# A change to a kernel

A Trainium2 kernel in raw Bass for eight cores. Each change is traced through the code before it is run; then its result is given, and at the end why.

## The inputs

From the reference program:

~~~python
kernel_name = 'mk_sandwich_d1_jaxref_2048_acc702'
def setup_inputs(seed: int = 0):
    np.random.seed(seed)
    _w = jnp.asarray
    def _L0_attn_setup():
        import jax, jax.numpy as jnp
        import numpy as np
        B, L, C, K = (4, 1024, 32, 64)
        key = jax.random.key(seed)
        k1, k2, k3, k4, k5 = jax.random.split(key, 5)
        scale = 1.0 / np.sqrt(K)
        return {'x': jax.random.normal(k1, (B, L, C * K), dtype=jnp.float32), 'Wqkv': jax.random.normal(k2, (C, K, 3 * K), dtype=jnp.float32) * scale, 'bqkv': jax.random.normal(k3, (C, 3 * K), dtype=jnp.float32) * 0.02, 'Wout': jax.random.normal(k4, (K, K), dtype=jnp.float32) * scale, 'bout': jax.random.normal(k5, (K,), dtype=jnp.float32) * 0.02}
    _L0_attn_in = _L0_attn_setup()
    def _L0_ffn_setup():
        import jax, jax.numpy as jnp
        import numpy as np
        DIM_IN = 2048
        DIM_HIDDEN = 8192
        key = jax.random.key(seed)
        k_x, k_g, k_u, k_d = jax.random.split(key, 4)
        s_in = 1.0 / np.sqrt(DIM_IN)
        s_hid = 1.0 / np.sqrt(DIM_HIDDEN)
        x = jax.random.normal(k_x, (4, 2048, DIM_IN), dtype=jnp.float32)
        w_gate = jax.random.uniform(k_g, (DIM_HIDDEN, DIM_IN), jnp.float32, -s_in, s_in)
        w_up = jax.random.uniform(k_u, (DIM_HIDDEN, DIM_IN), jnp.float32, -s_in, s_in)
        w_down = jax.random.uniform(k_d, (DIM_IN, DIM_HIDDEN), jnp.float32, -s_hid, s_hid)
        return {'x': x, 'w_gate': w_gate, 'w_up': w_up, 'w_down': w_down}
    _L0_ffn_in = _L0_ffn_setup()
    _d = {
        "L0_attn_x": _L0_attn_in["x"],
        "L0_attn_Wqkv": _L0_attn_in["Wqkv"],
        "L0_attn_bqkv": _L0_attn_in["bqkv"],
        "L0_attn_Wout": _L0_attn_in["Wout"],
        "L0_attn_bout": _L0_attn_in["bout"],
        "L0_ffn_w_gate": _L0_ffn_in["w_gate"],
        "L0_ffn_w_up": _L0_ffn_in["w_up"],
        "L0_ffn_w_down": _L0_ffn_in["w_down"],
    }
    _x0 = _d["L0_attn_x"]
    _d["L0_attn_x"] = jax.random.normal(jax.random.fold_in(jax.random.key(seed), 1), (4, 4096, 2048), dtype=_x0.dtype)
    del _x0
    return _d
~~~

## The kernel

This version passes the check below. Parts that the changes do not touch are left out, as marked.

~~~python
import numpy as np
import concourse.bass as bass
import concourse.mybir as mybir
from concourse.bass_utils import run_bass_kernel_spmd
F32 = mybir.dt.float32
BF16 = mybir.dt.bfloat16
AF = mybir.ActivationFunctionType
ALU = mybir.AluOpType
NCORES = 8
D = 2048
HID = 8192
TOK = 2048
TS = 64
NS = TOK // TS
STEPS = 8
NG = NS * STEPS
W = 512
SPW = W // TS
NW = TOK // W
NHT = HID // 128
NFT = D // 128
# ... lines 22 to 55 stand in the diff
    prev = {}
    held = {}
    for g in range(NG):
# ... lines 59 to 87 stand in the diff
    wgT = nc.dram_tensor("wgH", [HID, D], F32, kind="ExternalInput").ap()
    wuT = nc.dram_tensor("wuH", [HID, D], F32, kind="ExternalInput").ap()
    wdT = nc.dram_tensor("wdH", [HID, D], F32, kind="ExternalInput").ap()
    wqkv_d = nc.dram_tensor("wqkv", [128, 48 * 128], F32, kind="ExternalInput").ap()
    wout_d = nc.dram_tensor("wout4", [128, 128], F32, kind="ExternalInput").ap()
    bias_d = nc.dram_tensor("bias8", [8, 1024], F32, kind="ExternalInput").ap()
    ind_d = nc.dram_tensor("ind", [24, W], F32, kind="ExternalInput").ap()
    ident_d = nc.dram_tensor("ident", [128, 128], F32, kind="ExternalInput").ap()
    bo_d = nc.dram_tensor("bo", [128, 1], F32, kind="ExternalInput").ap()
    wc = nc.dram_tensor("wc", [GRP * 128, PITCH], BF16, kind="Internal").ap()[:, 0:D]
    x2w = nc.dram_tensor("x2w", [NS * 128, NFT * TS], BF16, kind="Internal").ap()
    yT = nc.dram_tensor("yT", [D, TOK], F32, kind="ExternalOutput").ap()
    x2v = x2w.rearrange("(s p) c -> p s c", p=128)
    yTv = yT.rearrange("(f p) tok -> p f tok", p=128)
    A_ = nc.alloc_sbuf_tensor
    wqkv_sb = A_("wqkv_sb", [128, 48 * 128], BF16)
    wout_sb = A_("wout_sb", [128, 128], BF16)
    ones_sb = A_("ones_sb", [128, 128], BF16)
    ident_sb = A_("ident_sb", [128, 128], BF16)
    ind_sb = A_("ind_sb", [24, W], BF16)
    brow_sb = A_("brow_sb", [24, 1024], BF16)
    bo_sb = A_("bo_sb", [128, 1], F32)
    cst_sb = A_("cst_sb", [128, 2], F32)
    nc.const_aps.register(F32, EPS, cst_sb.ap()[:, 0:1])
    nc.const_aps.register(F32, 1.0, cst_sb.ap()[:, 1:2])
    w_sb = [A_(f"w_sb{i}", [128, 16 * 128], BF16) for i in range(RING)]
    xs_sb = A_("xs_sb", [128, (XR + 2) * NFT * TS], BF16)
    xn1_sb = [A_(f"xn1_sb{i}", [128, NFT * TS], BF16) for i in range(2)]
    kd_sb = [A_(f"kd_sb{i}", [128, 32 * TS], BF16) for i in range(2)]
    q_sb = [A_(f"q_sb{i}", [128, 16 * TS], BF16) for i in range(2)]
    v_sb = [A_(f"v_sb{i}", [128, 16 * TS], BF16) for i in range(2)]
    es_sb = [A_(f"es_sb{i}", [128, 2 * 32 * TS], BF16) for i in range(3)]
    zs_sb = A_("zs_sb", [128, 2 * 16 * TS], BF16)
# ... lines 121 to 130 stand in the diff
    m_sb = [A_(f"m_sb{i}", [128, W], BF16) for i in range(2)]
    sq4_sb = A_("sq4_sb", [128, W], BF16)
    mean4_sb = A_("mean4_sb", [128, W], F32)
    var4_sb = A_("var4_sb", [128, W], F32)
    a4_sb = A_("a4_sb", [128, W], BF16)
    b4_sb = A_("b4_sb", [128, W], BF16)
    P_ = nc.alloc_psum_tensor
    fps = [P_(f"fps{i}", [128, W], F32) for i in range(4)]
    cps = [P_(f"cps{i}", [128, W], F32) for i in range(2)]
    qps = P_("qps", [128, W], F32)
    sps = P_("sps", [128, W], F32)
    xs = xs_sb.ap().rearrange("p (r f t) -> p r f t", r=XR + 2, f=NFT)
    gated = gated_sb.ap()
    x2r = gated[:, 16 * W:32 * W]
# ... lines 145 to 150 stand in the diff
        return t.rearrange("p (j t) -> p j t", t=TS)
    def over_f(row, n=NFT):
        return row.unsqueeze(1).broadcast_to([128, n, row.shape[-1]])
    sem = {n: nc.alloc_semaphore(n) for n in (
        "wqkv_in", "wout_in", "ind_in", "ident_in", "bias_in", "bo_in", "brow_in", "x2r_in",
        "ffn_mm", "z_mm", "ctx_mm", "qkv_mm", "stat_mm", "y2stat_mm",
        "act_chain", "exp_done", "rz_done", "sig_done", "y2_done", "sq4_done", "qkv_out",
        "ao_done", "sq_done", "msq_done", "rstd_done", "mean4_done", "ex4_done", "rstd4_done",
        "const_done", "brow_done", "dve_chain", "s_done", "z_done", "u_done", "p_done", "pre_done",
        "t1_done", "gated_done", "var_done", "stat_free", "x2_done", "xn2_done", "xn1_done",
        "var4_done", "fin_done")}
    for i in range(4):
        sem[f"y_out{i}"] = nc.alloc_semaphore(f"y_out{i}")
    for i in range(XR):
        for n in ("x_in", "x2_out"):
# ... lines 166 to 174 stand in the diff
            src = wgT if i % 2 == 0 else wuT
            return src[(i // 2) * 128:(i // 2 + 1) * 128, :]
        dt, qr = divmod(i - GU, 4)
        r0 = (qr * 16 + dt) * 128
        return wdT[r0:r0 + 128, :]
    with nc.Block() as block:
        @block.gpsimd
        def _(p):
            def load_x(s):
                b = s % XR
                if s >= XR:
                    p.wait_ge(sem[f"x2_out{b}"], 16 * (s // XR))
                    p.wait_ge(sem["xn2_done"], s - XR + 1)
                p.dma_start(out=xs[:, b, :, :], in_=xH[s * 128:(s + 1) * 128, :]
# ... lines 189 to 194 left out
            for s in range(1, XR):
                load_x(s)
            for kind, n in pool_order():
# ... lines 198 to 223 stand in the diff
                            ).then_inc(sem[f"x2_out{c % XR}"], 16)
            def residual(w):
                for b in range(XR):
                    s.wait_ge(sem[f"x2_out{b}"], 16 * len(range(b, SPW * (w + 1), XR)))
                s.wait_ge(sem["ffn_mm"], GRP * (w + 1))
# ... lines 229 to 235 stand in the diff
            s.dma_start(out=gated[0:8, 0:2048].bitcast(F32), in_=bias_d).then_inc(sem["bias_in"], 16)
            s.dma_start(out=bo_sb.ap(), in_=bo_d).then_inc(sem["bo_in"], 16)
            s.wait_ge(sem["brow_done"], 1)
            for part in range(3):
                s.dma_start(out=brow_sb.ap()[8 * part:8 * part + 8, :],
                            in_=gated[0:8, (4 + part) * 1024:(5 + part) * 1024]
                            ).then_inc(sem["brow_in"], 16)
            for g in range(0, END + 6):
                c, k = divmod(g - 13, STEPS)
# ... lines 245 to 255 stand in the diff
                    residual(NW - 1)
            s.wait_ge(sem["bo_in"], 16)
# ... lines 258 to 264 stand in the diff
                s.wait_ge(sem[f"y_out{b}"], 16 * NW)
        @block.tensor
        def _(t):
# ... lines 268 to 274 stand in the diff
                    t.wait_ge(sem["t1_done" if i % 2 == 0 else "gated_done"], w * NHT + h - 1)
                elif w and i < 2:
                    t.wait_ge(sem["y2_done"], NDT * w - 1 + i)
                elif w:
                    t.wait_ge(sem["mean4_done" if i == 2 else "ex4_done"], w)
                elif i >= 2:
                    t.wait_ge(sem["rz_done"], G1)
                for ft in range(NFT):
                    mm = t.matmul(out=fps[(i + 2) % 4].ap(),
                                  lhsT=w_sb[n % RING].ap()[:, ft * 128:(ft + 1) * 128],
                                  rhs=xn2_sb[w % 2].ap()[:, ft * W:(ft + 1) * W],
                                  start=(ft == 0), stop=(ft == NFT - 1))
                mm.then_inc(sem["ffn_mm"], 1)
# ... lines 288 to 294 stand in the diff
                    t.wait_ge(sem["t1_done"], w * NHT + NHT - 1)
                elif qr == 0 and dt == 1:
                    t.wait_ge(sem["gated_done"], w * NHT + NHT - 1)
                elif qr == 0:
                    t.wait_ge(sem["y2_done"], w * NDT + dt - 1)
                for sh in range(16):
                    h = 16 * qr + sh
                    mm = t.matmul(out=fps[2 + dt % 2].ap(),
                                  lhsT=w_sb[n % RING].ap()[:, sh * 128:(sh + 1) * 128],
                                  rhs=gated[:, h * W:(h + 1) * W],
                                  start=(h == 0), stop=(h == NHT - 1))
                mm.then_inc(sem["ffn_mm"], 1)
            def y2_stats(w, dt):
# ... lines 308 to 312 left out
                t.matmul(out=fps[0].ap(), lhsT=ones_sb.ap(),
                         rhs=xn2_sb[w % 2].ap()[:, dt * W:(dt + 1) * W],
                         start=(dt == 0), stop=(dt == NDT - 1), skip_group_check=True)
                t.wait_ge(sem["sq4_done"], n + 1)
                t.matmul(out=fps[1].ap(), lhsT=ones_sb.ap(), rhs=sq4_sb.ap(),
                         start=(dt == 0), stop=(dt == NDT - 1), skip_group_check=True
                         ).then_inc(sem["y2stat_mm"], 1)
            def ffn(w, i):
                if i < GU:
                    gate_up(w, i)
                else:
                    down(w, i)
                if i == 0 and w:
                    y2_stats(w - 1, NDT - 1)
                if i >= GU + 5 and (i - GU - 5) % 4 == 0:
                    y2_stats(w, (i - GU - 5) // 4)
            def context(g):
                c, k = divmod(g, STEPS)
                if g == 0:
                    t.wait_ge(sem["wout_in"], 16)
                if k == 0 and c:
                    t.wait_ge(sem["ao_done"], c)
                if g < G1:
                    t.wait_ge(sem["p_done"], g + 1)
                else:
                    t.wait_ge(sem["pre_done"], g - G1 + 1)
                halves = (0, 1) if g < G1 else (0,)
                for b in (0, 1):
                    for j in halves:
                        for par in (0, 1):
                            mm = t.matmul(
                                out=jt(cps[b].ap()[64 * par:64 * par + 64, :]),
                                lhsT=wout_sb.ap()[:, 64 * par:64 * par + 64],
                                rhs=es4(g)[:, j, 16 * b + par:16 * b + 16:2, :],
                                start=(k == 0 and j == 0),
                                stop=(k == STEPS - 1 and j == halves[-1]),
                                tile_position=(0, 64 * par), skip_group_check=True)
                mm.then_inc(sem["ctx_mm"], 1)
            def sum_z(g):
# ... lines 352 to 356 left out
                for e in range(32):
                    mm = t.matmul(out=jt(fps[g % 2].ap()[:, 0:2 * TS]), lhsT=ident_sb.ap(),
                                  rhs=es4(g)[:, :, e, :], start=(e == 0), stop=(e == 31))
                mm.then_inc(sem["z_mm"], 1)
            def qkv(c, k):
# ... lines 362 to 370 left out
                x = jt(xn1_sb[c % 2].ap())
                t.matmul(out=qps.ap(), lhsT=brow_sb.ap()[:, k * 128:(k + 1) * 128], rhs=ind_sb.ap(),
                         start=True, stop=False, skip_group_check=True)
                for i in range(8):
                    out = qps.ap()[:, i * TS:(i + 1) * TS]
                    if k < 4:
                        cp, r0 = 8 * (k // 2) + i, 64 * (k % 2)
                        mm = t.matmul(out=out,
                                      lhsT=wqkv_sb.ap()[r0:r0 + 64, cp * 128:(cp + 1) * 128],
                                      rhs=x[r0:r0 + 64, cp, :], start=False, stop=(i == 7),
                                      tile_position=(r0, 0), skip_group_check=True)
                    else:
                        j = 8 * (k - 4) + i
                        mm = t.matmul(out=out, lhsT=wqkv_sb.ap()[:, (16 + j) * 128:(17 + j) * 128],
# ... lines 385 to 422 stand in the diff
        @block.scalar
        def _(a):
            chain = [0]
            def act(**kw):
                a.activation(**kw).then_inc(sem["act_chain"], 1)
                chain[0] += 1
                a.wait_ge(sem["act_chain"], chain[0])
            def silu(w, i):
                n = w * NHT + i // 2
                e1 = e1_sb.ap()
                a.wait_ge(sem["ffn_mm"], GRP * w + i + 1)
                if n:
                    a.wait_ge(sem["sig_done"], n)
                act(out=e1, in_=fps[(i + 2) % 4].ap(), func=AF.Exp, scale=-1.0)
                act(out=e1, in_=e1, func=AF.Ln, bias=1.0)
                if n >= 2:
                    a.wait_ge(sem["gated_done"], n - 1)
                a.activation(out=m_sb[n % 2].ap(), in_=e1, func=AF.Exp, scale=-1.0
                             ).then_inc(sem["sig_done"], 1)
            def y2_out(w, dt):
                n = w * NDT + dt
                y = xn2_sb[w % 2].ap()[:, dt * W:(dt + 1) * W]
                a.wait_ge(sem["ffn_mm"], GRP * w + GU + 4 * dt + 4)
# ... lines 446 to 450 left out
                a.activation(out=sq4_sb.ap(), in_=y, func=AF.Square).then_inc(sem["sq4_done"], 1)
            def ffn(w, i):
                if i < GU:
                    if i % 2 == 0:
                        silu(w, i)
                elif (i - GU) % 4 == 3:
                    y2_out(w, (i - GU) // 4)
# ... lines 458 to 464 stand in the diff
                             ).then_inc(sem["ex4_done"], 1)
            def rstd4(w):
                a.wait_ge(sem["var4_done"], w + 1)
# ... lines 468 to 486 stand in the diff
                elif ln == 2:
                    a.wait_ge(sem["x2_done"], c + 1)
                else:
                    a.wait_ge(sem["ao_done"], c + 1)
                if n:
                    a.wait_ge(sem["stat_mm"], n)
                a.activation(out=xs[:, SQ, :, :], in_=xs[:, r, :, :], func=AF.Square
                             ).then_inc(sem["sq_done"], 1)
            def attn_out(c):
                a.wait_ge(sem["ctx_mm"], STEPS * (c + 1))
                if c == 0:
                    a.wait_ge(sem["bo_in"], 16)
                else:
                    a.wait_ge(sem["x2_done"], c)
                a.activation(out=xs[:, AO, 0:8, :], in_=jt(cps[0].ap()), func=AF.Identity,
                             bias=bo_sb.ap()[:, 0:1])
                a.activation(out=xs[:, AO, 8:16, :], in_=jt(cps[1].ap()), func=AF.Identity,
                             bias=bo_sb.ap()[:, 0:1]).then_inc(sem["ao_done"], 1)
            def qkv_out(c, k):
                a.wait_ge(sem["qkv_mm"], 8 * c + k + 1)
                if k < 4:
                    dst = jt(kd_sb[c % 2].ap())[:, 16 * (k // 2) + k % 2:16 * (k // 2) + 16:2, :]
                elif k < 6:
                    dst = jt(q_sb[c % 2].ap()[:, (k - 4) * W:(k - 3) * W])
                else:
                    dst = jt(v_sb[c % 2].ap()[:, (k - 6) * W:(k - 5) * W])
                if c >= 2:
                    a.wait_ge(sem["u_done" if k >= 6 else "s_done"], STEPS * (c - 1))
                a.activation(out=dst, in_=jt(qps.ap()), func=AF.Copy).then_inc(sem["qkv_out"], 1)
            def inv_z(g):
                rz = rz_sb[g % 2].ap()
                if g < G1:
                    a.wait_ge(sem["z_mm"], g + 1)
                    z = fps[g % 2].ap()[:, 0:2 * TS]
                else:
                    a.wait_ge(sem["z_done"], g - G1 + 1)
                    z = zf_sb[g % 2].ap()
                if g >= 2:
                    a.wait_ge(sem["u_done"], g - 1)
                act(out=rz, in_=z, func=AF.Ln)
                a.activation(out=rz, in_=rz, func=AF.Exp, scale=-1.0).then_inc(sem["rz_done"], 1)
            def exp(g):
                es = es_bufs[es_buffer(g)]
                a.wait_ge(sem["s_done"], g + 1)
                a.activation(out=es, in_=es, func=AF.Exp, scale=0.125).then_inc(sem["exp_done"], 1)
            a.wait_ge(sem["const_done"], 2)
            for g in range(FIRST, END):
# ... lines 534 to 567 stand in the diff
                if 0 <= s + 1 < NS:
                    qkv_out(s + 1, k)
        @block.vector
        def _(v):
            chain = [0]
            def link(op):
                op.then_inc(sem["dve_chain"], 1)
                chain[0] += 1
            def linked():
                v.wait_ge(sem["dve_chain"], chain[0])
            def scores(g):
                c, k = divmod(g, STEPS)
                if k == 0:
                    v.wait_ge(sem["qkv_out"], 8 * c + 6)
                if prev_user[g] is not None:
                    v.wait_ge(sem["ctx_mm"], prev_user[g] + 1)
                q = jt(q_sb[c % 2].ap())[:, 2 * k:2 * k + 2, :]
                kd = jt(kd_sb[c % 2].ap())
                v.tensor_tensor(out=es4(g), in0=q.unsqueeze(2).broadcast_to([128, 2, 32, TS]),
                                in1=kd.unsqueeze(1).broadcast_to([128, 2, 32, TS]), op=ALU.mult
                                ).then_inc(sem["s_done"], 1)
# ... lines 589 to 601 left out
            def weigh(g):
                c, k = divmod(g, STEPS)
                es = es4(g)
                if k == 0:
                    v.wait_ge(sem["qkv_out"], 8 * c + 8)
                if g:
                    v.wait_ge(sem["p_done"], g)
                v.wait_ge(sem["rz_done"], g + 1)
                v.tensor_mul(out=u_sb.ap(), in0=v_sb[c % 2].ap()[:, 2 * k * TS:(2 * k + 2) * TS],
                             in1=rz_sb[g % 2].ap()).then_inc(sem["u_done"], 1)
                v.wait_ge(sem["u_done"], g + 1)
                u = jt(u_sb.ap()).unsqueeze(2).broadcast_to([128, 2, 32, TS])
                v.tensor_tensor(out=es, in0=es, in1=u, op=ALU.mult).then_inc(sem["p_done"], 1)
                if g < G1:
                    return
                v.wait_ge(sem["p_done"], g + 1)
                v.tensor_add(out=es[:, 0, :, :], in0=es[:, 0, :, :], in1=es[:, 1, :, :]
                             ).then_inc(sem["pre_done"], 1)
# ... lines 620 to 624 left out
            def up_half(w, i):
# ... lines 626 to 628 left out
                v.wait_ge(sem["ffn_mm"], GRP * w + i + 1)
                if w and h >= 32:
                    v.wait_ge(sem[f"y_out{(h - 32) // 8}"], 16 * w)
                if w == 0 and h < 16:
# ... lines 633 to 670 stand in the diff
                    v.tensor_add(out=x, in0=x, in1=dst).then_inc(sem["x2_done"], 1)
                elif ln == 2:
# ... lines 673 to 678 stand in the diff
                link(v.tensor_mul(out=t, in0=mean4_sb.ap(), in1=mean4_sb.ap()))
                v.wait_ge(sem["ex4_done"], w + 1)
                linked()
# ... lines 682 to 702 stand in the diff
            v.memset(cst_sb.ap()[:, 1:2], 1.0).then_inc(sem["const_done"], 1)
            b8 = gated[0:8, 0:2048].bitcast(F32)
            rest = gated[0:8, 2048:4096].bitcast(F32)
            part = [gated[0:8, (4 + i) * 1024:(5 + i) * 1024] for i in range(3)]
            v.wait_ge(sem["bias_in"], 16)
            link(v.tensor_copy(out=part[0], in_=b8))
            linked()
            link(v.tensor_sub(out=rest, in0=b8, in1=part[0]))
            linked()
            link(v.tensor_copy(out=part[1], in_=rest))
            linked()
            link(v.tensor_sub(out=rest, in0=rest, in1=part[1]))
# ... lines 715 to 749 stand in the diff
def _host_inputs(L0_attn_x, L0_attn_Wqkv, L0_attn_bqkv, L0_attn_Wout,
                 L0_attn_bout, L0_ffn_w_gate, L0_ffn_w_up, L0_ffn_w_down):
    xt = np.asarray(L0_attn_x, dtype=np.float32).reshape(-1, D)
# ... lines 753 to 793 left out
    for i in range(NCORES):
        xs = xt[i * TOK:(i + 1) * TOK]
# ... lines 796 to 814 left out
~~~

## The check

Each version is built for the chip and then run in the instruction-level simulator with its race detector on. The run must end, and the outputs must be finite and agree with the reference within bounds. A version can fail by a data race, a semaphore race, a deadlock, NaN or inf, wrong values, a read of memory that it has not written, or a refusal by the build. The simulator fills memory that was never written with NaN and refuses most reads of bytes that still belong to an earlier tile. The race detector takes semaphore waits and drains, with what follows from them, as order. Queue order serves between TensorE's matmuls and transposes, except in the row-tile case below; on another engine it does not order a compute instruction's write after an earlier compute instruction's read, whatever the distance. It also counts as data races, when nothing orders them, two engines on one PSUM bank and 32-partition quadrant, reads included; two matmuls from different row tiles of one tiling mode into one bank and quadrant; and two Pool instructions in which different Q7 cores both read or both write the same 16 partitions, the cores being counted from each operand's start partition. A wait on an engine's compute instruction covers its earlier compute instructions. Most reads of SBUF or PSUM bytes last written under another tensor's name are refused, padding included.

## Change 1, to the kernel above

~~~diff
--- before.py
+++ after.py
@@ -22,34 +22,38 @@
 NDT = D // 128
 EPS = 1e-5
 INV = 1.0 / D
-G0 = 70
+G0 = 71
 GRP = 192
 GU = 2 * NHT
 WSLOTS = GRP // 3
+GU_SLOTS = 39
 FIRST = -2 * STEPS
-END = G0 + NW * WSLOTS + 7
+END = G0 + NW * WSLOTS + 13
 RING = 5
 CAST_SEMS = 4
 XR = 5
 AO = XR
 SQ = XR + 1
 PITCH = D + 64
-LNK = {3: 2, 2: 4, 1: 6}
 G1 = G0 - 1
 G2 = (G1 + 3) // 4 * 4
+PRECAST = 127
+UNSTORED = 40
 def window_slot(g):
     if g < G0 or g >= G0 + NW * WSLOTS:
         return None, None
     return (g - G0) // WSLOTS, (g - G0) % WSLOTS
+def first_group(m):
+    if m <= GU_SLOTS:
+        return m * GU // GU_SLOTS
+    return GU + (m - GU_SLOTS) * (GRP - GU) // (WSLOTS - GU_SLOTS)
 def groups_of(g):
     w, m = window_slot(g)
-    return [] if w is None else [(p, w, 3 * m + p) for p in range(3)]
+    return [] if w is None else [(i - first_group(m), w, i) for i in range(first_group(m), first_group(m + 1))]
 def weighed_in(g):
     return g + 2 if g < G1 else g + 1
-def context_in(g):
-    return g + 3 if g < G1 else g + 2
 def steps_in(slot_of, g):
-    return [n for n in (g - 3, g - 2, g - 1) if 0 <= n < NG and slot_of(n) == g]
+    return [n for n in (g - 2, g - 1) if 0 <= n < NG and slot_of(n) == g]
 def es_buffer(g):
     return g % 4 if g < G2 else (g - G2) % 3
 def es_users():
@@ -59,29 +63,53 @@
         prev[g] = held.get(es_buffer(g))
         held[es_buffer(g)] = g
     return prev
-def ln_subchunk(ln, s):
-    c = s + 2 if ln == 1 else s - 1
-    return c if 0 <= c < NS else None
-def stat_uses():
-    n = {}
-    for g in range(FIRST, END):
-        s, k = divmod(g, STEPS)
-        for ln in (3, 2, 1):
-            c = ln_subchunk(ln, s)
-            if k == LNK[ln] and c is not None:
-                n[ln, c] = len(n)
-    return n
-def casts_before(s):
-    return 29 + 10.5 * (s - 5) if s <= 11 else 108 + 13.8 * (s - 12)
+def parts_of(kind, c):
+    if kind == "B":
+        return [(2, c, 0)]
+    return [(ln, d, at) for ln, d, at in ((1, c + 3, 0), (3, c, 1)) if 0 <= d < NS]
+def columns_of(kind, c):
+    at = [p[2] for p in parts_of(kind, c)]
+    return at[0], at[-1] + 1
+def stat_order():
+    phase = {}
+    part = {}
+    for c in range(-3, NS):
+        for kind in ("A", "B"):
+            if kind == "A" or c >= 0:
+                phase[kind, c] = len(phase)
+                for ln, d, _ in parts_of(kind, c):
+                    part[ln, d] = len(part)
+    return phase, part
+def subchunk(g, k):
+    s, at = divmod(g, STEPS)
+    return s - 1 if at == k and s - 1 >= -3 and s - 1 < NS else None
+def direct(w, i):
+    return i >= PRECAST if w == 0 else w == 1 and i >= GRP - UNSTORED
+def stored(w, i):
+    return direct(w, i) and (w == 1 or i < GRP - UNSTORED)
+def casts_into(n):
+    return sum(direct(*divmod(t, GRP)) for t in range(n % RING, n + 1, RING))
+def arrival(n):
+    b = n % RING
+    if direct(*divmod(n, GRP)):
+        return f"w_cast{b}", 16 * casts_into(n)
+    return f"w_in{b}", 16 * (n // RING + 1 - casts_into(n))
+def store_count(n):
+    return sum(stored(*divmod(t, GRP)) for t in range(n % RING, n, RING))
 def pool_order():
-    out = []
-    nxt = XR
-    for n in range(GRP):
-        while nxt < NS and n >= casts_before(nxt):
-            out.append(("x", nxt))
-            nxt += 1
-        out.append(("w", n))
-    return out + [("x", s) for s in range(nxt, NS)]
+    order = []
+    for s in range(XR, NS):
+        order.append((8 * s - 22, "x", s))
+    for n in range(PRECAST):
+        order.append((n / 1.1 - 10 if n < 90 else G0 + 2 + (n - 90) / 1.6, "cast", n))
+    for g in range(G0, G0 + 2 * WSLOTS):
+        for _, w, i in groups_of(g):
+            if direct(w, i):
+                order.append((g - 1, "direct", GRP * w + i))
+    casts = max(t for t, kind, _ in order if kind == "cast")
+    loads = min(t for t, kind, _ in order if kind == "direct")
+    assert casts <= loads, (casts, loads)
+    return [(kind, n) for _, kind, n in sorted(order)]
 def build_program():
     nc = bass.Bass("TRN2", target_bir_lowering=False)
     xH = nc.dram_tensor("xH", [NS * 128, NFT * TS], F32, kind="ExternalInput").ap()
@@ -121,10 +149,10 @@
     zf_sb = [A_(f"zf_sb{i}", [128, 2 * TS], BF16) for i in range(2)]
     rz_sb = [A_(f"rz_sb{i}", [128, 2 * TS], BF16) for i in range(2)]
     u_sb = A_("u_sb", [128, 2 * TS], BF16)
-    msq_sb = A_("msq_sb", [128, TS], F32)
-    var_sb = A_("var_sb", [128, TS], F32)
-    a_sb = A_("a_sb", [128, TS], BF16)
-    b_sb = A_("b_sb", [128, TS], BF16)
+    msq_sb = A_("msq_sb", [128, 2 * TS], F32)
+    var_sb = A_("var_sb", [128, 2 * TS], F32)
+    a_sb = A_("a_sb", [128, 2 * TS], BF16)
+    b_sb = A_("b_sb", [128, 2 * TS], BF16)
     xn2_sb = [A_(f"xn2_sb{i}", [128, NFT * W], BF16) for i in range(2)]
     gated_sb = A_("gated_sb", [128, NHT * W], BF16)
     e1_sb = A_("e1_sb", [128, W], F32)
@@ -145,6 +173,7 @@
     x2rv = x2r.rearrange("p (s f t) -> p f s t", s=SPW, f=NFT)
     stage = gated[:, 32 * W:64 * W].bitcast(F32)
     es_bufs = [b.ap() for b in es_sb] + [gated[:, 56 * W:64 * W]]
+    sums = sps.ap()[:, 0:4 * TS].rearrange("p (l a t) -> p l a t", l=2, a=2)
     def es4(g):
         return es_bufs[es_buffer(g)].rearrange("p (j e t) -> p j e t", j=2, e=32)
     def jt(t):
@@ -166,9 +195,11 @@
             sem[f"{n}{i}"] = nc.alloc_semaphore(f"{n}{i}")
     for i in range(RING):
         sem[f"w_in{i}"] = nc.alloc_semaphore(f"w_in{i}")
+        sem[f"w_cast{i}"] = nc.alloc_semaphore(f"w_cast{i}")
+        sem[f"w_out{i}"] = nc.alloc_semaphore(f"w_out{i}")
     for i in range(CAST_SEMS):
         sem[f"cast{i}"] = nc.alloc_semaphore(f"cast{i}")
-    use = stat_uses()
+    phase, part = stat_order()
     prev_user = es_users()
     def w_source(i):
         if i < GU:
@@ -198,26 +229,48 @@
                 if kind == "x":
                     load_x(n)
                     continue
+                if kind == "direct":
+                    b = n % RING
+                    p.wait_ge(sem["ffn_mm"], n - RING + 1)
+                    if store_count(n):
+                        p.wait_ge(sem[f"w_out{b}"], 16 * store_count(n))
+                    p.dma_start(out=w_sb[b].ap(), in_=w_source(n % GRP)).then_inc(sem[f"w_cast{b}"], 16)
+                    continue
                 b = n % CAST_SEMS
                 if n >= CAST_SEMS:
                     p.wait_ge(sem[f"cast{b}"], 16 * (n // CAST_SEMS))
                 p.dma_start(out=wc[n * 128:(n + 1) * 128, :], in_=w_source(n)
                             ).then_inc(sem[f"cast{b}"], 16)
             for b in range(CAST_SEMS):
-                p.wait_ge(sem[f"cast{b}"], 16 * (GRP // CAST_SEMS))
+                p.wait_ge(sem[f"cast{b}"], 16 * len(range(b, PRECAST, CAST_SEMS)))
             for b in range(XR):
                 p.wait_ge(sem[f"x_in{b}"], 16 * len(range(b, NS, XR)))
+            for b in range(RING):
+                last = GRP * NW - 1 - (GRP * NW - 1 - b) % RING
+                p.wait_ge(sem[f"w_cast{b}"], 16 * casts_into(last))
         @block.sync
         def _(s):
             def load_w(n):
                 b = n % RING
-                i = n % GRP
+                w, i = divmod(n, GRP)
                 if n >= RING:
                     s.wait_ge(sem["ffn_mm"], n - RING + 1)
-                if n < GRP:
+                if store_count(n):
+                    s.wait_ge(sem[f"w_out{b}"], 16 * store_count(n))
+                if w == 0:
                     s.wait_ge(sem[f"cast{i % CAST_SEMS}"], 16 * (i // CAST_SEMS + 1))
+                elif w == 1 and stored(0, i):
+                    s.wait_ge(sem[f"w_out{i % RING}"], 16 * (store_count(i) + 1))
+                elif w == 2 and stored(1, i):
+                    s.wait_ge(sem[f"w_out{(GRP + i) % RING}"], 16 * (store_count(GRP + i) + 1))
                 s.dma_start(out=w_sb[b].ap(), in_=wc[i * 128:(i + 1) * 128, :]
                             ).then_inc(sem[f"w_in{b}"], 16)
+            def store_w(n):
+                b = n % RING
+                i = n % GRP
+                s.wait_ge(sem[f"w_cast{b}"], 16 * casts_into(n))
+                s.dma_start(out=wc[i * 128:(i + 1) * 128, :], in_=w_sb[b].ap()
+                            ).then_inc(sem[f"w_out{b}"], 16)
             def spill(c):
                 s.wait_ge(sem["x2_done"], c + 1)
                 s.dma_start(out=x2v[:, c, :], in_=xs[:, c % XR, :, :]
@@ -229,7 +282,7 @@
                 s.dma_start(out=x2r.rearrange("p (s c) -> p s c", s=SPW),
                             in_=x2v[:, SPW * w:SPW * (w + 1), :]).then_inc(sem["x2r_in"], 16)
             def store(w, b):
-                s.wait_ge(sem["fin_done"], 4 * w + b + 1)
+                s.wait_ge(sem["fin_done"], 8 * w + 2 * b + 2)
                 s.dma_start(out=yTv[:, 4 * b:4 * b + 4, w * W:(w + 1) * W],
                             in_=stage[:, b * 4 * W:(b + 1) * 4 * W]
                             .rearrange("p (f t) -> p f t", f=4)).then_inc(sem[f"y_out{b}"], 16)
@@ -245,11 +298,14 @@
                 if k == 0 and 0 <= c < NS:
                     spill(c)
                 w, m = divmod(g - G0, WSLOTS)
-                if 1 <= w <= NW and 5 <= m <= 8:
-                    store(w - 1, m - 5)
+                if 1 <= w <= NW and m in (5, 7, 9, 11):
+                    store(w - 1, (m - 5) // 2)
                 for _, ww, i in groups_of(g + 2):
                     n = GRP * ww + i
-                    load_w(n)
+                    if not direct(ww, i):
+                        load_w(n)
+                    if n >= 3 and stored(*divmod(n - 3, GRP)):
+                        store_w(n - 3)
                     if ww >= 1 and i == RING - 1:
                         residual(ww - 1)
                 if g == G0 + NW * WSLOTS:
@@ -258,7 +314,9 @@
             s.wait_ge(sem["brow_in"], 48)
             s.wait_ge(sem["x2r_in"], 16 * NW)
             for b in range(RING):
-                s.wait_ge(sem[f"w_in{b}"], 16 * len(range(b, GRP * NW, RING)))
+                last = GRP * NW - 1 - (GRP * NW - 1 - b) % RING
+                s.wait_ge(sem[f"w_in{b}"], 16 * (last // RING + 1 - casts_into(last)))
+                s.wait_ge(sem[f"w_out{b}"], 16 * store_count(GRP * NW + (b - GRP * NW) % RING))
             for b in range(XR):
                 s.wait_ge(sem[f"x2_out{b}"], 16 * len(range(b, NS, XR)))
             for b in range(4):
@@ -268,7 +326,8 @@
             def gate_up(w, i):
                 n = GRP * w + i
                 h = i // 2
-                t.wait_ge(sem[f"w_in{n % RING}"], 16 * (n // RING + 1))
+                loaded, count = arrival(n)
+                t.wait_ge(sem[loaded], count)
                 if i == 0:
                     t.wait_ge(sem["xn2_done"], SPW * (w + 1))
                 if i >= 4:
@@ -288,7 +347,8 @@
             def down(w, i):
                 n = GRP * w + i
                 dt, qr = divmod(i - GU, 4)
-                t.wait_ge(sem[f"w_in{n % RING}"], 16 * (n // RING + 1))
+                loaded, count = arrival(n)
+                t.wait_ge(sem[loaded], count)
                 if dt == 0:
                     t.wait_ge(sem["gated_done"], w * NHT + 16 * (qr + 1))
                 if qr == 0 and dt == 0:
@@ -385,38 +445,41 @@
                                       rhs=x[:, j % 16, :], start=False, stop=(i == 7),
                                       skip_group_check=True)
                 mm.then_inc(sem["qkv_mm"], 1)
-            def stats(ln, c):
-                n = use[ln, c]
-                r = AO if ln == 3 else c % XR
-                if n:
-                    t.wait_ge(sem["stat_free"], n)
-                t.wait_ge(sem["sq_done"], n + 1)
+            def stats(kind, c, ln, d, at):
+                if at == columns_of(kind, c)[0] and phase[kind, c]:
+                    t.wait_ge(sem["stat_free"], phase[kind, c])
+                t.wait_ge(sem["sq_done"], part[ln, d] + 1)
+                r = AO if ln == 3 else d % XR
                 for ft in range(NFT):
-                    mm = t.matmul(out=sps.ap()[:, 0:2 * TS].rearrange("p (a t) -> p a t", a=2),
+                    mm = t.matmul(out=sps.ap()[:, 2 * TS * at:2 * TS * (at + 1)]
+                                  .rearrange("p (a t) -> p a t", a=2),
                                   lhsT=ones_sb.ap(), rhs=xs[:, r:SQ + 1:SQ - r, ft, :],
-                                  start=(ft == 0), stop=(ft == NFT - 1))
+                                  start=(ft == 0), stop=(ft == NFT - 1), skip_group_check=True)
                 mm.then_inc(sem["stat_mm"], 1)
+            def stats_in(g):
+                for kind, ln, k in (("A", 1, 1), ("A", 3, 2), ("B", 2, 5)):
+                    c = subchunk(g, k)
+                    if c is not None and (kind, c) in phase:
+                        for l, d, at in parts_of(kind, c):
+                            if l == ln:
+                                stats(kind, c, l, d, at)
             t.wait_ge(sem["const_done"], 1)
             for g in range(FIRST, END):
                 s, k = divmod(g, STEPS)
+                if g - 1 >= G1 and 0 <= g - 2 < NG:
+                    context(g - 2)
                 for p, w, i in groups_of(g):
                     if p == 0:
                         ffn(w, i)
-                for n in steps_in(context_in, g):
-                    context(n)
+                stats_in(g)
                 if 0 <= g - 1 < G1:
                     sum_z(g - 1)
+                if g - 1 < G1 and 0 <= g - 2:
+                    context(g - 2)
                 if 0 <= s + 1 < NS:
                     qkv(s + 1, k)
                 for p, w, i in groups_of(g):
-                    if p == 1:
-                        ffn(w, i)
-                for ln in (3, 2, 1):
-                    c = ln_subchunk(ln, s)
-                    if k == LNK[ln] and c is not None:
-                        stats(ln, c)
-                for p, w, i in groups_of(g):
-                    if p == 2:
+                    if p >= 1:
                         ffn(w, i)
                 if g == G0 + NW * WSLOTS:
                     y2_stats(NW - 1, NDT - 1)
@@ -458,7 +521,7 @@
             def moments4(w):
                 a.wait_ge(sem["y2stat_mm"], NDT * (w + 1))
                 if w:
-                    a.wait_ge(sem["fin_done"], 4 * w)
+                    a.wait_ge(sem["fin_done"], 8 * w)
                 a.activation(out=mean4_sb.ap(), in_=fps[0].ap(), func=AF.Copy, scale=INV
                              ).then_inc(sem["mean4_done"], 1)
                 a.activation(out=var4_sb.ap(), in_=fps[1].ap(), func=AF.Copy, scale=INV
@@ -468,19 +531,23 @@
                 act(out=var4_sb.ap(), in_=var4_sb.ap(), func=AF.Ln, bias=EPS)
                 a.activation(out=a4_sb.ap(), in_=var4_sb.ap(), func=AF.Exp, scale=-0.5
                              ).then_inc(sem["rstd4_done"], 1)
-            def mean_sq(ln, c):
-                n = use[ln, c]
-                a.wait_ge(sem["stat_mm"], n + 1)
-                a.activation(out=msq_sb.ap(), in_=sps.ap()[:, 0:TS], func=AF.Square, scale=INV
-                             ).then_inc(sem["msq_done"], 1)
-            def rstd(ln, c):
-                n = use[ln, c]
-                a.wait_ge(sem["var_done"], n + 1)
-                act(out=var_sb.ap(), in_=var_sb.ap(), func=AF.Ln, bias=EPS)
-                a.activation(out=a_sb.ap(), in_=var_sb.ap(), func=AF.Exp, scale=-0.5
+            def columns(tile, kind, c):
+                lo, hi = columns_of(kind, c)
+                return tile.ap()[:, lo * TS:hi * TS]
+            def mean_sq(kind, c):
+                lo, hi = columns_of(kind, c)
+                ln, d, _ = parts_of(kind, c)[-1]
+                a.wait_ge(sem["stat_mm"], part[ln, d] + 1)
+                a.activation(out=jt(columns(msq_sb, kind, c)), in_=sums[:, lo:hi, 0, :], func=AF.Square,
+                             scale=INV).then_inc(sem["msq_done"], 1)
+            def rstd(kind, c):
+                a.wait_ge(sem["var_done"], phase[kind, c] + 1)
+                var = columns(var_sb, kind, c)
+                act(out=var, in_=var, func=AF.Ln, bias=EPS)
+                a.activation(out=columns(a_sb, kind, c), in_=var, func=AF.Exp, scale=-0.5
                              ).then_inc(sem["rstd_done"], 1)
             def squares(ln, c):
-                n = use[ln, c]
+                n = part[ln, c]
                 r = AO if ln == 3 else c % XR
                 if ln == 1:
                     a.wait_ge(sem[f"x_in{r}"], 16 * (c // XR + 1))
@@ -534,34 +601,35 @@
                 s, k = divmod(g, STEPS)
                 w, m = divmod(g - G0, WSLOTS)
                 for p, ww, i in groups_of(g - 1):
-                    if p == 2:
+                    if p >= 2:
                         ffn(ww, i)
-                for ln in (2, 1):
-                    c = ln_subchunk(ln, s)
-                    if k == LNK[ln] and c is not None:
-                        squares(ln, c)
-                for ln in (3, 2, 1):
-                    c = ln_subchunk(ln, s)
-                    if k == LNK[ln] + 1 and c is not None:
-                        mean_sq(ln, c)
-                if G1 <= g - 1 < NG:
-                    inv_z(g - 1)
                 if 0 <= g < NG:
                     exp(g)
-                if 0 <= g - 1 < G1:
+                if 0 <= g - 1 < NG:
                     inv_z(g - 1)
-                for ln in (3, 2, 1):
-                    c = ln_subchunk(ln, s)
-                    if k == LNK[ln] + 1 and c is not None:
-                        rstd(ln, c)
+                c = subchunk(g, 1)
+                if c is not None and c >= 0:
+                    attn_out(c)
+                for kind, k1, k2 in (("A", 2, 3), ("B", 5, 6)):
+                    c = subchunk(g, k1)
+                    if c is not None and (kind, c) in phase:
+                        mean_sq(kind, c)
+                    c = subchunk(g, k2)
+                    if c is not None and (kind, c) in phase:
+                        rstd(kind, c)
                 if 1 <= w <= NW and m == 0:
                     moments4(w - 1)
                 if 1 <= w <= NW and m == 1:
                     rstd4(w - 1)
-                c = ln_subchunk(3, s)
-                if k == 1 and c is not None:
-                    attn_out(c)
+                c = subchunk(g, 0)
+                if c is not None and c + 3 < NS:
+                    squares(1, c + 3)
+                c = subchunk(g, 1)
+                if c is not None and c >= 0:
                     squares(3, c)
+                c = subchunk(g, 4)
+                if c is not None and c >= 0:
+                    squares(2, c)
                 for p, ww, i in groups_of(g):
                     if p < 2:
                         ffn(ww, i)
@@ -633,38 +701,38 @@
                     v.wait_ge(sem["brow_in"], 48)
                 v.tensor_mul(out=gated[:, h * W:(h + 1) * W], in0=m_sb[n % 2].ap(),
                              in1=fps[(i + 2) % 4].ap()).then_inc(sem["gated_done"], 1)
-            def variance(ln, c):
-                n = use[ln, c]
-                v.wait_ge(sem["msq_done"], n + 1)
-                v.scalar_tensor_tensor(out=var_sb.ap(), in0=sps.ap()[:, TS:2 * TS], scalar=INV,
-                                       in1=msq_sb.ap(), op0=ALU.mult, op1=ALU.subtract
-                                       ).then_inc(sem["var_done"], 1)
-            def shift(ln, c):
-                n = use[ln, c]
-                v.wait_ge(sem["rstd_done"], n + 1)
-                v.scalar_tensor_tensor(out=b_sb.ap(), in0=sps.ap()[:, 0:TS], scalar=INV,
-                                       in1=a_sb.ap(), op0=ALU.mult, op1=ALU.mult
-                                       ).then_inc(sem["stat_free"], 1)
-            def normalise(ln, c):
-                n = use[ln, c]
-                shift(ln, c)
-                x = xs[:, c % XR, :, :]
+            def variance(kind, c):
+                lo, hi = columns_of(kind, c)
+                v.wait_ge(sem["msq_done"], phase[kind, c] + 1)
+                v.scalar_tensor_tensor(out=jt(var_sb.ap()[:, lo * TS:hi * TS]), in0=sums[:, lo:hi, 1, :],
+                                       scalar=INV, in1=jt(msq_sb.ap()[:, lo * TS:hi * TS]),
+                                       op0=ALU.mult, op1=ALU.subtract).then_inc(sem["var_done"], 1)
+            def shift(kind, c):
+                lo, hi = columns_of(kind, c)
+                v.wait_ge(sem["rstd_done"], phase[kind, c] + 1)
+                v.scalar_tensor_tensor(out=jt(b_sb.ap()[:, lo * TS:hi * TS]), in0=sums[:, lo:hi, 0, :],
+                                       scalar=INV, in1=jt(a_sb.ap()[:, lo * TS:hi * TS]),
+                                       op0=ALU.mult, op1=ALU.mult).then_inc(sem["stat_free"], 1)
+            def normalise(kind, c, ln, d, at):
+                scale = a_sb.ap()[:, at * TS:(at + 1) * TS]
+                offset = b_sb.ap()[:, at * TS:(at + 1) * TS]
+                x = xs[:, d % XR, :, :]
                 if ln == 3:
                     src = dst = xs[:, AO, :, :]
                 elif ln == 2:
                     src = x
-                    o = (c % SPW) * TS
-                    dst = xn2_sb[c // SPW % 2].ap().rearrange("p (f t) -> p f t", f=NFT
+                    o = (d % SPW) * TS
+                    dst = xn2_sb[d // SPW % 2].ap().rearrange("p (f t) -> p f t", f=NFT
                                                               )[:, :, o:o + TS]
                 else:
                     src = x
-                    dst = jt(xn1_sb[c % 2].ap())
-                    if c >= 2:
-                        v.wait_ge(sem["qkv_mm"], 8 * (c - 1))
-                link(v.tensor_tensor(out=dst, in0=src, in1=over_f(a_sb.ap()), op=ALU.mult))
-                v.wait_ge(sem["stat_free"], n + 1)
+                    dst = jt(xn1_sb[d % 2].ap())
+                    if d >= 2:
+                        v.wait_ge(sem["qkv_mm"], 8 * (d - 1))
+                link(v.tensor_tensor(out=dst, in0=src, in1=over_f(scale), op=ALU.mult))
+                v.wait_ge(sem["stat_free"], phase[kind, c] + 1)
                 linked()
-                op = v.tensor_tensor(out=dst, in0=dst, in1=over_f(b_sb.ap()), op=ALU.subtract)
+                op = v.tensor_tensor(out=dst, in0=dst, in1=over_f(offset), op=ALU.subtract)
                 if ln == 3:
                     link(op)
                     linked()
@@ -673,6 +741,21 @@
                     op.then_inc(sem["xn2_done"], 1)
                 else:
                     op.then_inc(sem["xn1_done"], 1)
+            def normalise_in(g):
+                for kind, k in (("A", 2), ("B", 5)):
+                    c = subchunk(g, k)
+                    if c is not None and (kind, c) in phase:
+                        variance(kind, c)
+                for kind, k in (("A", 3), ("B", 6)):
+                    c = subchunk(g, k)
+                    if c is not None and (kind, c) in phase:
+                        shift(kind, c)
+                for kind, ln, k in (("A", 3, 3), ("A", 1, 4), ("B", 2, 6)):
+                    c = subchunk(g, k)
+                    if c is not None and (kind, c) in phase:
+                        for l, d, at in parts_of(kind, c):
+                            if l == ln:
+                                normalise(kind, c, l, d, at)
             def variance4(w):
                 t = e4
                 v.wait_ge(sem["mean4_done"], w + 1)
@@ -682,21 +765,21 @@
                 v.tensor_sub(out=var4_sb.ap(), in0=var4_sb.ap(), in1=t
                              ).then_inc(sem["var4_done"], 1)
             def finish(w, b):
-                y = xn2_sb[w % 2].ap()[:, b * 4 * W:(b + 1) * 4 * W]
-                y3 = y.rearrange("p (f t) -> p f t", f=4)
+                y = xn2_sb[w % 2].ap()[:, b * 2 * W:(b + 1) * 2 * W]
+                y3 = y.rearrange("p (f t) -> p f t", f=2)
                 if b == 0:
                     v.wait_ge(sem["rstd4_done"], w + 1)
                     link(v.tensor_mul(out=b4_sb.ap(), in0=mean4_sb.ap(), in1=a4_sb.ap()))
-                link(v.tensor_tensor(out=y3, in0=y3, in1=over_f(a4_sb.ap(), 4), op=ALU.mult))
+                link(v.tensor_tensor(out=y3, in0=y3, in1=over_f(a4_sb.ap(), 2), op=ALU.mult))
                 linked()
-                link(v.tensor_tensor(out=y3, in0=y3, in1=over_f(b4_sb.ap(), 4), op=ALU.subtract))
+                link(v.tensor_tensor(out=y3, in0=y3, in1=over_f(b4_sb.ap(), 2), op=ALU.subtract))
                 linked()
                 v.wait_ge(sem["x2r_in"], 16 * (w + 1))
                 v.tensor_tensor(
-                    out=stage[:, b * 4 * W:(b + 1) * 4 * W]
-                    .rearrange("p (f s t) -> p f s t", f=4, s=SPW),
-                    in0=y.rearrange("p (f s t) -> p f s t", f=4, s=SPW),
-                    in1=x2rv[:, 4 * b:4 * b + 4, :, :], op=ALU.add).then_inc(sem["fin_done"], 1)
+                    out=stage[:, b * 2 * W:(b + 1) * 2 * W]
+                    .rearrange("p (f s t) -> p f s t", f=2, s=SPW),
+                    in0=y.rearrange("p (f s t) -> p f s t", f=2, s=SPW),
+                    in1=x2rv[:, 2 * b:2 * b + 2, :, :], op=ALU.add).then_inc(sem["fin_done"], 1)
             e4 = stage[:, 0:W]
             v.memset(ones_sb.ap(), 1.0).then_inc(sem["const_done"], 1)
             v.memset(cst_sb.ap()[:, 0:1], EPS)
@@ -715,35 +798,29 @@
             linked()
             v.tensor_copy(out=part[2], in_=rest).then_inc(sem["brow_done"], 1)
             for g in range(FIRST, END):
-                s, k = divmod(g, STEPS)
                 w, m = divmod(g - G0, WSLOTS)
                 if G1 <= g - 1 < NG:
                     sum_z(g - 1)
-                if 0 <= g < NG:
-                    scores(g)
-                for ln in (3, 2, 1):
-                    c = ln_subchunk(ln, s)
-                    if k == LNK[ln] + 1 and c is not None:
-                        variance(ln, c)
-                if 1 <= w <= NW and m == 1:
-                    variance4(w - 1)
                 for p, ww, i in groups_of(g - 1):
                     if i < GU and i % 2 == 1 and p >= 1:
                         up_half(ww, i)
-                    elif i < GU and i % 2 == 0 and p == 2:
+                    elif i < GU and i % 2 == 0 and p >= 2:
                         gate_half(ww, i)
-                for n in steps_in(weighed_in, g):
-                    weigh(n)
+                if 1 <= w <= NW and m == 1:
+                    variance4(w - 1)
+                if 0 <= g - 2 < G1:
+                    weigh(g - 2)
+                if 0 <= g + 1 < NG:
+                    scores(g + 1)
+                if G1 <= g - 1 < NG:
+                    weigh(g - 1)
                 for p, ww, i in groups_of(g):
                     if i < GU and i % 2 == 1 and p == 0:
                         up_half(ww, i)
                     elif i < GU and i % 2 == 0 and p < 2:
                         gate_half(ww, i)
-                for ln in (3, 2, 1):
-                    c = ln_subchunk(ln, s)
-                    if k == LNK[ln] + 1 and c is not None:
-                        normalise(ln, c)
-                if 1 <= w <= NW and 2 <= m <= 5:
+                normalise_in(g)
+                if 1 <= w <= NW and 2 <= m <= 9:
                     finish(w - 1, m - 2)
     return nc
 _PROG = [None]
~~~

### Trace

1. The diff, in its order.
- Constants: `G0` 71, so `G1` 70 and `G2` 72. `GU_SLOTS = 39` gives 3 or 4 groups in a gate/up slot and 2 or 3 in a down slot. `END` grows by 6 beyond the shift. `PRECAST`, `UNSTORED`.
- Layer-norm statistics: phases "A" (ln 1 and ln 3 together, `sps` columns 0:128 and 128:256) and "B" (ln 2); `msq_sb`, `var_sb`, `a_sb`, `b_sb` double.
- Pool: pre-casts, then "direct" loads into `w_sb` on `w_cast{b}`.
- Sync: `store_w` to `wc` on `w_out{b}`; output stores at m = 5, 7, 9, 11.
- Tensor: `arrival`, `stats_in`, context at g-2. Scalar and Vector: reordered loops; `scores(g + 1)`.
- `finish`: eight pieces of 2*W in slots m = 2..9, formerly four in m = 2..5.

2. Group maps. `first_group(38)` = 124, `first_group(39)` = 128, `first_group(64)` = 128 + 25*64/25 = 192. All 192 groups are covered. In `pool_order` the last pre-cast n = 126 has key 73 + 36/1.6 = 95.5. The first direct load, i = 127, is in slot 38, g = 109, key 108. The assertion holds.

3. Can the weight ring lose order? A direct load of n waits `ffn_mm` n-4, so the matmuls of n-5 are finished, and `w_out` for every earlier store from that buffer. `store_w(n - 5)` is issued when Sync handles n-2, before it needs n. A later reload of a row of `wc` waits `store_count(...) + 1` stores. Casts and plain loads count on separate semaphores, so no count is shared. Closed by `p.wait_ge(sem[f"w_out{b}"], 16 * store_count(n))` and the `elif` waits of `load_w`.

4. Can `scores(g + 1)` deadlock? With four buffers, at g = 10 it writes group 11 and waits for context(7), issued by Tensor at g = 9 after weigh(7) on Vector at g = 9. With three buffers, scores(75) at g = 74 waits for context(72), first on Tensor at g = 74; its `pre_done` comes from weigh(72) on Vector at g = 73. At the switch, Vector at g = 71 runs weigh(69), scores(72), weigh(70); scores(72) waits for context(68), on Tensor at g = 70. No cycle in these trips.

5. Statistics. Squares are issued as (1, c+3) at k = 0, (3, c) at k = 1, (2, c) at k = 4, which is the order of `part`. Stats follow at k = 1, 2, 5. `stats` for ln 3 starts with `start=True` in the same bank as the finished ln 1 sums; the Trainium skill's PSUM page says such a matmul clears bits and not data, and nothing more is accumulated into ln 1, so its sums survive. `mean_sq` waits for the last part, `variance` waits `msq_done`, `shift` waits `rstd_done`, and the next phase's first `stats` waits `stat_free`. Phase B writes `a_sb` column 0 at k = 6 after `var_done`, incremented by a Vector instruction later than the ln 1 normalise at k = 4; that wait covers the read. The chain is ordered.

6. `xn1_sb`: d is normalised at g = 8(d-2)+4. The previous reader of that buffer, qkv(d-2), runs at g = 8(d-3)..8(d-3)+7, and `qkv_mm >= 8(d-1)` is waited. `x2_done` for c is at g = 8c+11, and its spill at Sync g = 8c+13. x(s) has Pool key 8s-22, after xn2 of s-5 at g = 8s-26. Nothing circular.

7. `finish` in time. Window 1 slot 0 is g = 71 + 64 = 135. `finish(0, b)` runs at m = b + 2: b = 0 at g = 137, b = 4 at 141, b = 5 at 142, b = 6 at 143, b = 7 at 144. It works in place on `xn2_sb[w % 2]`, here `xn2_sb[0]`; piece b holds f = 2b and 2b+1.

8. Who else writes `xn2_sb[0]` then? The ln 2 normalise uses `xn2_sb[d // SPW % 2]`, so d = 16 selects 16 // 8 % 2 = 0, with o = 0: tokens 0..63 of all 16 f. It is called through `("B", 2, 6)`: `subchunk(142, 6)` has divmod(142, 8) = (17, 6) and returns 16. So it runs at g = 142, in `normalise_in(g)`, which precedes `finish(w - 1, m - 2)` in the same trip. Pieces 5, 6 and 7 have not run by then.

9. Did the earlier schedule keep these apart? With `G0 = 70`, the four pieces ran at g = 136..139, and ln 2 of subchunk 16 ran at `LNK[2] + 1` = 5, g = 141. The spread to eight pieces closes that gap and crosses it.

10. Is there a wait between the two at g = 142? ln 2's last operation is `op = v.tensor_tensor(out=dst, in0=dst, in1=over_f(offset), op=ALU.subtract)`, which increments `xn2_done`; Vector does not wait on it. Phase A has nothing at k = 6. The next instruction is that of `finish(0, 5)`: b is not 0, so it is `link(v.tensor_tensor(out=y3, in0=y3, in1=over_f(a4_sb.ap(), 2), op=ALU.mult))`, with no wait before it. It reads and overwrites f = 10, 11, tokens 0..63, just written and also read (`in0=dst`) by the subtract. Both the read after the write and the write after the read lack order; the Trainium skill's VectorE page warns that its DRAIN does not make a same-engine read-after-write safe.

11. Could the values survive regardless? No: f = 10..15 of the first 64 tokens of window 0's y are replaced by subchunk 16's normalised activations, and those activations are then rescaled and shifted before window 2 reads them. The same crossing returns for window 1: `finish(1, 5)` and ln 2 of subchunk 24 are both at g = 206.

12. The other side: the ln 2 write at g = 142 against finish(0, 4)'s read at 141 is ordered by `v.wait_ge(sem["u_done"], g + 1)` in weigh(141), which covers earlier Vector instructions. That does nothing for finish(0, 5), which is issued after it.

13. `x2r` (h = 16..31) is read until m = 9; up_half for h = 16 (i = 33, p = 1 of m = 10) writes at m = 11. Its waits are partly left out, so no fault is set down there.

14. Ranking: no build refusal or deadlock appeared in the traced parts. The certain fault is the unordered overlap on `xn2_sb[0]` at g = 142. The detector should meet it as a data race before outputs are compared; without the detector the result would be wrong values.

Verdict before the run: it fails with a data race (chance of passing: 4 in 100).

### Result

The version failed with a data race.

~~~text
RaceCondition: Single-core race (core 0)
READ(xn2_sb0) without proper synchronization with prior op WRITE(xn2_sb0) which is DVE instruction #1236, but this READ is only synchronized with DVE instructions through #1235.
Prior Instruction I-33805 : DVE TensorTensor out=[dt.bfloat16@xn2_sb0_set:[[8192, 128], [512, 16], [1, 64]]] in=[dt.bfloat16@xn2_sb0_set:[[8192, 128], [512, 16], [1, 64]], dt.bfloat16@b_sb_set:[[128, 128], [0, 16], [1, 64]]] op=AluOpType.subtract  update:S[xn2_done]++1
Current Instruction I-33806 : DVE TensorTensor out=[dt.bfloat16@xn2_sb0_set+5120:[[8192, 128], [1, 1024]]] in=[dt.bfloat16@xn2_sb0_set+5120:[[8192, 128], [1, 1024]], dt.bfloat16@a4_sb_set:[[512, 128], [0, 2], [1, 512]]] op=AluOpType.mult  update:S[dve_chain]++1
~~~

## Trying a fix

Steps 8 to 10 found it: I-33805 is ln 2's subtract for subchunk 16 at g = 142, DVE #1236, and I-33806 is the multiply of `finish(0, 5)`, offset 5120 = 5*2*W, synchronised through #1235. All eight pieces must finish before that trip; a wait alone would still corrupt values.

~~~diff
--- before.py
+++ after.py
@@ -821,6 +821,7 @@
                         gate_half(ww, i)
                 normalise_in(g)
-                if 1 <= w <= NW and 2 <= m <= 9:
-                    finish(w - 1, m - 2)
+                if 1 <= w <= NW and 2 <= m <= 5:
+                    finish(w - 1, 2 * (m - 2))
+                    finish(w - 1, 2 * (m - 2) + 1)
     return nc
 _PROG = [None]
~~~

Pieces 0..7 now run at g = 137..140 and 201..204, before ln 2 at 142 and 206. The `u_done` wait of the next trip's weigh covers their last reads. `fin_done` still totals eight per window, and the stores only find their counts earlier. `x2r` is also released well before up_half reaches h = 16. Buffer space is unchanged. The main risk is a second fault in the reordered loops or the weight ring, hidden by this one. Chance of passing: 77 in 100.

The patched version passed the check.

The run confirms that the overlap is gone from the check; the patched version was not run on a chip. The patch cures the fault by moving the pieces. It gives up the spread over eight slots, back to four, but keeps the eight smaller pieces. The cause's "must finish before that trip" is too strict: pieces placed before `normalise_in(g)` in the same trip, and ordered, would also precede the overwrite.

## Why change 1 failed

The rule that decides the case is in the message: a Vector read of bytes that an earlier Vector instruction wrote must be synchronized with that instruction. The Trainium skill's VectorE page likewise says the DRAIN does not make a same-engine read-after-write safe.

By the code the output on a chip would be wrong too (not run). Before the change, the last piece came two trips before ln 2 of subchunk 16, and the `u_done` waits of `weigh` in the trips between ordered its accesses before that write.

The trace in hindsight. Steps 7 to 10 hold and decided it. Step 11's second crossing recounts right: window 2 starts at 199, so m = 7 is g = 206, with subchunk 24 on buffer 1; a third would need subchunk 32, which `NS` excludes.

The patched version keeps the weight ring, `scores(g + 1)` and the paired statistics, so its pass agrees with steps 3 to 6, as far as the check goes. Step 13 rested partly on left-out lines and claimed no fault.

To carry over. When a change delays work on a reused buffer or spreads it over more slots, recompute where its last piece falls against the place where the next user of that buffer first writes it. Where the two are compute instructions that touch the same bytes, the last piece must come first, and, except between TensorE's matmuls and transposes outside the row-tile case, a wait or an explicit drain must order the two.
